# A change to a kernel

A Trainium2 kernel in raw Bass for eight cores. Each change is traced through the code before it is run; then its result is given, and at the end why.

## The inputs

The reference program's inputs, by name, type and shape, before any split over the cores:

~~~text
L0_attn_x: float32 [16, 2048, 1024]
L0_attn_Wk: float32 [1024, 1024]
L0_attn_Wq: float32 [1024, 1024]
L0_attn_Wv: float32 [1024, 1024]
L0_attn_Wo: float32 [1024, 1024]
L0_attn_bo: float32 [1024]
L0_ffn_w1: float32 [4096, 1024]
L0_ffn_conv_w: float32 [4096, 1, 3]
L0_ffn_conv_b: float32 [4096]
L0_ffn_w2: float32 [1024, 4096]
~~~

## The kernel

This version passes the check below. Parts that the changes do not touch are left out, as marked.

~~~python
import numpy as np
import ml_dtypes
import concourse.bass as bass
import concourse.mybir as mybir
from concourse.bass_utils import run_bass_kernel_spmd
F32 = mybir.dt.float32
BF16 = mybir.dt.bfloat16
I16 = mybir.dt.int16
FP8 = mybir.dt.float8e4
ALU = mybir.AluOpType
AF = mybir.ActivationFunctionType
AX = mybir.AxisListType
C_RND = 1.5 * 2.0 ** 23
N_CORES = 8
NSEQ = 2
L = 2048
NB = L // 128
TT = 512
NT = L // TT
NTB = TT // 128
NG = NSEQ * NT
D = 1024
KC = 8
NPAIR = 8
M = 64
GRP = L // M
DH = 4096
NHC = 32
ITERS = 6
EPS_LN = 1e-5
NPC = 16
LAG = 3
BF = ml_dtypes.bfloat16
MAX_GROUPS = ((0, 8), (8, 16), (16, 24), (24, 30), (30, 32))
MAX_AFTER = {g[1] - 1: i for i, g in enumerate(MAX_GROUPS)}
A_FROM, A_TO = 2, 25
def a_slots(hc):
    n = A_TO - A_FROM
    lo, hi = hc - A_FROM, hc - A_FROM + 1
    if hc < A_FROM or hc >= A_TO:
        return range(0)
    return range(lo * NHC // n, hi * NHC // n)
class Own:
    def __init__(self, eng, sem):
        self.eng = eng
        self.sem = sem
        self.n = 0
    def inc(self, ins):
        ins.then_inc(self.sem, 1)
        self.n += 1
        return self.n
    def wait(self, n=None):
        self.eng.wait_ge(self.sem, self.n if n is None else n)
class Kernel:
    def __init__(self):
# ... lines 56 to 63 left out
            def _(sp):
                self.sp_program(sp)
            @block.tensor
            def _(pe):
                self.pe_program(pe)
            @block.vector
            def _(ve):
                self.dve_program(ve)
            @block.scalar
            def _(ac):
                self.act_program(ac)
            @block.gpsimd
            def _(gp):
                self.gp_program(gp)
    def dram(self, name, shape, dt, kind="Internal"):
        return self.nc.dram_tensor(name, list(shape), dt, kind=kind).ap()
    def inp(self, name, shape, dt):
        return self.dram(name, shape, dt, kind="ExternalInput")
    def host_const(self, name, arr, dt):
        self.hosts[name] = arr
        return self.inp(name, arr.shape, dt)
# ... lines 85 to 103 left out
        self.xq_sp = self.dram("xq_sp", [NG, 128, KC, TT], BF16)
# ... lines 105 to 108 left out
    def on_chip(self):
        nc = self.nc
        def sb(name, f, dt):
            return nc.alloc_sbuf_tensor(name, [128, f], dt).ap()
        hx = self.hx = sb("hx", 16384, F32)
        ag = self.ag = sb("ag", 8192, F32)
        wr = self.wr = sb("wr", 16384, F32)
        rs = self.rs = sb("rs", 10760, F32)
        self.pb = [nc.alloc_psum_tensor("pb%d" % i, [128, 512], F32).ap()
# ... lines 118 to 124 left out
        self.cw2 = sb("cw2_sb", 3 * NHC, F32)
        self.cb = sb("cb_sb", NHC, F32)
# ... lines 127 to 134 left out
        def c(i, n=1):
            return cell[:, i:i + n]
# ... lines 137 to 159 left out
        self.sc2 = [c(184, 4), c(188, 4)]
        self.xnT = hx[:, 0:8192].bitcast(BF16)
        self.v = hx[:, 8192:16384].bitcast(BF16)
        self.a1 = ag[:, 0:4096].bitcast(BF16)
        self.a3 = ag[:, 4096:8192].bitcast(BF16)
# ... lines 165 to 190 left out
        self.pP = rs[:, 5120:5632]
        self.u = rs[:, 5632:6144]
        self.y = rs[:, 6144:6656]
        self.blk = rs[:, 6656:6784]
        self.p3 = rs[:, 6912:7936].bitcast(BF16)
        self.p3t = rs[:, 7936:8960].bitcast(BF16)
        self.w1f = wr[:, 0:8192].bitcast(FP8)
        self.w2f = wr[:, 8192:16384].bitcast(FP8)
        self.h2q = ag.bitcast(BF16)
        self.hb = [rs[:, 0:514], rs[:, 516:1030]]
        self.accA = [rs[:, 1032:1544], rs[:, 1544:2056]]
        self.accB = rs[:, 2056:2568]
        self.macc = rs[:, 2568:3080]
        self.qa = [rs[:, 3080 + i * 256:3336 + i * 256].bitcast(I16)
                   for i in (0, 1)]
        self.xa = [rs[:, 3592 + i * 512:4104 + i * 512] for i in range(4)]
        self.invbc = [rs[:, 5640 + i * 512:6152 + i * 512] for i in (0, 1)]
        self.xq = [rs[:, 6664 + i * 2048:8712 + i * 2048].bitcast(BF16)
                   for i in (0, 1)]
    def h2s(self, i):
        return self.hx[:, i * 512:(i + 1) * 512]
    def semaphores(self):
        names = """own_dve own_gp bar const ones blk bo
        w_v w_q w_k w_kt w_qt w_o inv_st inv_ld
        x_ld0 x_ld1 x_ld2 ln_mv ln_rstd ln_xn ln_z ln_rd ln_q ln_tx ln_tq ln_ex
        ln_eq ln_seam xl xq_st v_ps v_ev0 v_ev1
        xlb ql_ps kl_ps qbd kbd kl_ev s2_ps s2_nm s2_exp x2_ev xt_ps xt_ev c_ps
        w0_ps w0_ev u_ev0 w2_ps w2_ev w2_dv w34_ps w_nx p_nx u_ps u_ev
        a3_ps a3_ev0 a3_ev1 a1_ps a1_ev0 a1_ev1
        l3_ps l3_mx l3_nm p3_exp p3_tp p3_cp o_ps o_ev zt_ps zt_ev g_ps g_ev0
        g_ev1
        l_ps l_nm l_exp l_sm l_tp l_cp a_ps xb_ld0 xb_ld1 xb_bo xa_add xa_st0
        xa_st1
        wa_ld0 wa_ld1 wa_abs tot_ps wsc wt_ld0 wt_ld1 wt_dv wt_st0 wt_st1
        w1_ld w2_ld xq_ld0 xq_ld1 iv_ld0 iv_ld1 h_ps sm_ps h_ev h_edge h_a1 h_a3
        h_si mx m_tp m_dg m_bc q_ti q_cv ya yb ev_a ev_b r_ld0 r_ld1 r_ld2 r_ld3
        o_st0 o_st1 o_st2 o_st3""".split()
        self.S = {n: self.nc.alloc_semaphore(name=n) for n in names}
    def barrier(self, eng, who):
        self.n_bar[who] = self.n_bar.get(who, 0) + 1
        eng.drain().then_inc(self.S["bar"], 1)
        eng.wait_ge(self.S["bar"], 5 * self.n_bar[who])
    def sp_program(self, sp):
        S = self.S
        for dst, src in ((self.idb, self.idb_d), (self.idf, self.idf_d),
                         (self.eye, self.eye_d), (self.cw, self.cw_d),
                         (self.cb, self.cb_d)):
            sp.dma_start(out=dst, in_=src).then_inc(S["const"], 16)
        for b in range(NB + LAG):
            self.sp_ln(sp, 0, b)
# ... lines 241 to 246 left out
        sp.dma_start(out=self.blk, in_=self.blk_d).then_inc(S["blk"], 16)
# ... lines 248 to 266 left out
        sp.dma_start(out=self.blk, in_=self.blk_d).then_inc(S["blk"], 16)
# ... lines 268 to 274 left out
        for i in range(4):
            sp.dma_start(out=self.w1f.bitcast(BF16)[:, i * 4096:(i + 1) * 4096],
                         in_=self.w1_sp[:, i * 4096:(i + 1) * 4096]
                         ).then_inc(S["w1_ld"], 16)
        self.sp_xb_load(sp, 1, 0)
        for i in range(NB + 1):
# ... lines 281 to 288 left out
        for i in range(4):
            sp.dma_start(out=self.w2f.bitcast(BF16)[:, i * 4096:(i + 1) * 4096],
                         in_=self.w2_sp[:, i * 4096:(i + 1) * 4096]
                         ).then_inc(S["w2_ld"], 16)
        self.sp_xa_wait(sp, 1)
        sp.wait_ge(S["inv_st"], 32)
        self.barrier(sp, "sp")
        self.sp_ffn(sp)
    def sp_ln(self, sp, s, b):
        S = self.S
        if b < NB:
            g = s * NB + b
            if g >= 3:
                sp.wait_ge(S["ln_q"], g - 2)
            sp.dma_start(out=self.xt[g % 3],
                         in_=self.x_d[s, b * 128:b * 128 + 128, :]
                         ).then_inc(S["x_ld%d" % (g % 3)], 16)
    def sp_xq_store(self, sp, s, b):
        S = self.S
        if b >= 4 and b % 2 == 0 and (b - 4) // 2 < NB // 2:
            j = (b - 4) // 2
            t, half = divmod(j, 2)
            sp.wait_ge(S["ln_eq"], s * NB + 2 * j + 2)
            sp.dma_start(
                out=self.xq_sp[s * NT + t][:, :, half * 256:half * 256 + 256],
                in_=self.xqst.rearrange("p (kc c) -> p kc c", kc=KC)
            ).then_inc(S["xq_st"], 16)
    def sp_inv(self, sp, s):
        sp.wait_ge(self.S["ln_rd"], NB * (s + 1))
        sp.dma_start(out=self.inv_sp[s].rearrange("b p -> p b"),
                     in_=self.invsx[:, s * NB:(s + 1) * NB],
                     allow_slow_non_contiguous=True).then_inc(self.S["inv_st"], 16)
    def sp_abs_load(self, sp, k):
        S = self.S
        if k >= 2:
            sp.wait_ge(S["wa_abs"], k - 1)
        sp.dma_start(out=self.stg[k % 2], in_=self.weight_piece(k)
                     ).then_inc(S["wa_ld%d" % (k % 2)], 16)
    def weight_piece(self, k):
        if k < NPC:
            kc, half = divmod(k, 2)
            return self.w1_d[kc * 128:(kc + 1) * 128,
                             half * 2048:half * 2048 + 2048]
        k -= NPC
        return self.w2_d[k * 256:k * 256 + 256, :].rearrange(
            "(j p) c -> p j c", p=128)
    def sp_tern_load(self, sp, k):
        S = self.S
        if k >= 2:
            sp.wait_ge(S["wt_st%d" % (k % 2)], 16 * (k // 2))
        else:
            sp.wait_ge(S["wa_abs"], 2 * NPC - 1 + k)
        sp.dma_start(out=self.stg[k % 2], in_=self.weight_piece(k)
                     ).then_inc(S["wt_ld%d" % (k % 2)], 16)
    def sp_tern_store(self, sp, k):
        S = self.S
        dst = self.w1_sp if k < NPC else self.w2_sp
        sp.wait_ge(S["wt_dv"], 2 * (k + 1))
        sp.dma_start(out=dst[:, (k % NPC) * 1024:(k % NPC) * 1024 + 1024
                             ].rearrange("p (h c) -> p h c", h=2),
                     in_=self.stg[k % 2].bitcast(BF16).rearrange(
                         "p (h c) -> p h c", h=2)[:, :, 0:512]
                     ).then_inc(S["wt_st%d" % (k % 2)], 16)
    def sp_xb_load(self, sp, s, i):
        S = self.S
        if i < NB:
            g = s * NB + i
            if g >= 2:
                sp.wait_ge(S["xa_st%d" % (g % 2)], 16 * (g // 2))
            sp.dma_start(out=self.xb[g % 2],
                         in_=self.x_d[s, i * 128:i * 128 + 128, :]
                         ).then_inc(S["xb_ld%d" % (g % 2)], 16)
    def sp_xa_store(self, sp, s, i):
        S = self.S
        if 0 <= i < NB:
            g = s * NB + i
            sp.wait_ge(S["xa_add"], 2 * (g + 1))
            sp.dma_start(out=self.xa_sp[s, i * 128:i * 128 + 128, :],
                         in_=self.xb[g % 2]).then_inc(S["xa_st%d" % (g % 2)], 16)
    def sp_xa_wait(self, sp, s):
        for i in range(2):
            sp.wait_ge(self.S["xa_st%d" % i], 16 * (NB // 2) * (s + 1))
    def sp_xq(self, sp, gt):
        S = self.S
        s, t = divmod(gt, NT)
        if gt >= 2:
            sp.wait_ge(S["h_ps"], NHC * (gt - 1))
        sp.dma_start(out=self.xq[gt % 2].rearrange("p (kc c) -> p kc c", kc=KC),
                     in_=self.xq_sp[gt]).then_inc(S["xq_ld%d" % (gt % 2)], 16)
        if gt >= 2:
            sp.wait_ge(S["h_ev"], NHC * (gt - 1))
        sp.dma_start(
            out=self.invbc[gt % 2],
            in_=self.inv_sp[s, t * NTB:(t + 1) * NTB, :].rearrange(
                "(o b) p -> o (b p)", o=1).broadcast_to([128, TT])
        ).then_inc(S["iv_ld%d" % (gt % 2)], 16)
    def sp_ffn(self, sp):
        S = self.S
        self.sp_xq(sp, 0)
        for s in range(NSEQ):
            for o in (0, 1):
                flat = self.inv_sp[s].rearrange("b p -> (b p)")
                src = flat[512 - o:512 - o + 1025:512].rearrange("(o c) -> o c",
                                                                 o=1)
                sp.dma_start(out=self.invseam[:, s * 6 + o:s * 6 + o + 5:2],
                             in_=src.broadcast_to([128, 3]),
                             allow_slow_non_contiguous=True).then_inc(S["inv_ld"], 16)
        for gt in range(1, NG + 1):
            t = gt - 1
            if gt < NG:
                self.sp_xq(sp, gt)
            if t:
                self.sp_out(sp, t - 1, 1)
            self.sp_res(sp, t, 0)
            self.sp_out(sp, t, 0)
            self.sp_res(sp, t, 1)
        self.sp_out(sp, NG - 1, 1)
        for i in range(4):
            sp.wait_ge(S["o_st%d" % i], 16 * 2 * NG)
    def sp_res(self, sp, gt, half):
        S = self.S
        s, t = divmod(gt, NT)
        for tb in range(NTB):
            n = 2 * gt + half
            if n:
                sp.wait_ge(S["o_st%d" % tb], 16 * n)
            tok = t * TT + tb * 128
            sp.dma_start(out=self.xa[tb],
                         in_=self.xa_sp[s, tok:tok + 128,
                                        half * 512:half * 512 + 512]
                         ).then_inc(S["r_ld%d" % tb], 16)
    def sp_out(self, sp, gt, half):
        S = self.S
        s, t = divmod(gt, NT)
        for tb in range(NTB):
            sp.wait_ge(S["ev_b" if half else "ev_a"], gt * NTB + tb + 1)
            tok = t * TT + tb * 128
            sp.dma_start(out=self.out_d[s, tok:tok + 128,
                                        half * 512:half * 512 + 512],
                         in_=self.xa[tb]).then_inc(S["o_st%d" % tb], 16)
    def pe_program(self, pe):
        S = self.S
# ... lines 431 to 445 left out
    def pe_ln(self, pe, s, b):
        S = self.S
        g = s * NB + b
        pe.wait_ge(S["ln_z"], g + 1)
        if g:
            pe.wait_ge(S["ln_ex"], g)
        for kc in range(KC):
            ins = pe.transpose(self.pbf[5][:, kc * 128:(kc + 1) * 128],
                               self.z2[g % 2][:, kc * 128:(kc + 1) * 128],
# ... lines 455 to 459 left out
        for kc in range(KC):
# ... lines 461 to 464 left out
    def pe_v(self, pe, s, b, half):
        S = self.S
# ... lines 467 to 474 left out
        for kc in range(KC):
# ... lines 476 to 481 left out
    def pe_landmarks(self, pe, s):
        S = self.S
        pb = self.pb
        if s:
            pe.matmul(pb[3][:, 0:2 * NPC], self.ones, self.absacc, start=True,
                      stop=True).then_inc(S["tot_ps"], 1)
        pe.wait_ge(S["xlb"], s + 1)
        for name, slot, bank, sem in (("w_q", 0, 0, "ql_ps"),
# ... lines 490 to 532 left out
        pe.matmul(pb[0], self.blk, self.x2, start=True, stop=True
                  ).then_inc(S["c_ps"], 1)
        pe.wait_ge(S["xt_ev"], s + 1)
        pe.matmul(pb[1], self.blk, self.xT2, start=True, stop=True
                  ).then_inc(S["c_ps"], 1)
# ... lines 538 to 545 left out
    def pe_hop(self, pe, s, it, hop):
        S = self.S
        pb = self.pb
# ... lines 549 to 584 left out
    def pe_third_tp(self, pe, s, pr, q):
        S = self.S
# ... lines 587 to 598 left out
    def pe_third_o(self, pe, s, pr):
        S = self.S
        g = s * NPAIR + pr
        pe.wait_ge(S["p3_cp"], 4 * (g + 1))
        for tb in range(NB):
            ins = pe.matmul(self.pb[7][:, 256:384],
                            self.p3t[:, tb * 128:tb * 128 + 128],
                            self.v[:, tb * D + pr * 128:tb * D + pr * 128 + 128],
                            start=(tb == 0), stop=(tb == NB - 1))
        ins.then_inc(S["o_ps"], 1)
    def pe_third(self, pe, s):
        S = self.S
        pb = self.pb
# ... lines 612 to 668 left out
        for pr in range(NPAIR):
            for h in range(2):
                if pr >= 1:
                    pe.wait_ge(S["g_ev%d" % h], s * NPAIR + pr)
                pe.matmul(pb[5 + h], self.ztbd[:, pr * 128:(pr + 1) * 128],
                          self.slot[0][:, pr * D + h * 512:
                                       pr * D + h * 512 + 512],
                          start=True, stop=True).then_inc(S["g_ps"], 1)
    def pe_first(self, pe, s):
        S = self.S
        pb = self.pb
        for i in range(NB + LAG):
            if i < NB:
                g = s * NB + i
                for h in range(2):
                    if g:
                        pe.wait_ge(S["l_exp"], 2 * (g - 1) + h + 1)
                    for kc in range(KC):
                        ins = pe.matmul(
                            pb[h],
                            self.xnT[:, kc * L + i * 128:kc * L + i * 128 + 128],
                            self.a1[:, kc * D + h * 512:kc * D + h * 512 + 512],
                            start=(kc == 0), stop=(kc == KC - 1))
                    ins.then_inc(S["l_ps"], 1)
            if s == 0 and 2 <= i < NB + 2:
                self.pe_ln(pe, 1, i - 2)
            if s == 0 and i >= LAG:
                self.pe_v(pe, 1, i - LAG, 0)
            if 1 <= i <= NB:
                g = s * NB + i - 1
                pe.wait_ge(S["l_sm"], g + 1)
                if g:
                    pe.wait_ge(S["l_cp"], g)
                for j in range(KC):
                    ins = pe.transpose(self.pbf[2][:, j * 128:(j + 1) * 128],
                                       self.p1[g % 2][:, j * 128:(j + 1) * 128],
                                       self.idb)
                ins.then_inc(S["l_tp"], 1)
            if s == 0 and i >= LAG:
                self.pe_v(pe, 1, i - LAG, 1)
            if 1 <= i <= NB:
# ... lines 710 to 715 left out
                            pb[3 + h], self.s1t[g % 2][:, pr * 128:(pr + 1) * 128],
                            self.g[:, pr * D + h * 512:pr * D + h * 512 + 512],
                            start=(pr == 0), stop=(pr == NPAIR - 1))
                    ins.then_inc(S["a_ps"], 1)
    def pe_ffn(self, pe):
        S = self.S
        pb = self.pb
        pe.wait_ge(S["w1_ld"], 64)
        for gt in range(NG):
            pe.wait_ge(S["xq_ld%d" % (gt % 2)], 16 * (gt // 2 + 1))
            for hc in range(NHC):
                g = gt * NHC + hc
                if g >= 3:
                    pe.wait_ge(S["h_ev"], g - 2)
                for kc in range(KC):
                    ins = pe.matmul(pb[4 + g % 3],
                                    self.w1f[:, kc * DH + hc * 128:
                                             kc * DH + hc * 128 + 128],
                                    self.xq[gt % 2][:, kc * TT:(kc + 1) * TT],
                                    start=(kc == 0), stop=(kc == KC - 1))
                ins.then_inc(S["h_ps"], 1)
                if gt == 0:
                    if hc >= 4:
                        pe.wait_ge(S["h_edge"], hc - 3)
                    for kc in range(KC):
                        ins = pe.matmul(pb[hc % 4][:, 0:12],
                                        self.w1f[:, kc * DH + hc * 128:
                                                 kc * DH + hc * 128 + 128],
                                        self.xqseam[:, kc * 12:kc * 12 + 12],
                                        start=(kc == 0), stop=(kc == KC - 1))
                    ins.then_inc(S["sm_ps"], 1)
                else:
                    for k in a_slots(hc):
                        self.pe_second(pe, gt - 1, 0, k)
            for k in range(NHC):
                if gt:
                    self.pe_second(pe, gt - 1, 1, k)
                if k == 7:
                    pe.wait_ge(S["mx"], gt + 1)
                    for j in range(NTB):
                        ins = pe.transpose(pb[7][:, j * 128:(j + 1) * 128],
                                           self.macc[:, j * 128:(j + 1) * 128],
                                           self.idf)
                    ins.then_inc(S["m_tp"], 1)
                if k == 11:
                    pe.wait_ge(S["m_dg"], gt + 1)
                    pe.matmul(pb[7], self.ones, self.macc, start=True, stop=True
                              ).then_inc(S["m_bc"], 1)
        for half in range(2):
            for k in range(NHC):
                self.pe_second(pe, NG - 1, half, k)
    def pe_second(self, pe, gt, half, hc):
        S = self.S
        if half == 0:
            pe.wait_ge(S["q_cv"], gt * NHC + hc + 1)
            if gt == 0 and hc == 0:
                pe.wait_ge(S["w2_ld"], 64)
                pe.wait_ge(S["h_edge"], NHC)
        for tb in range(NTB):
            if hc == 0 and half:
                pe.wait_ge(S["ev_a"], gt * NTB + tb + 1)
            elif hc == 0 and gt:
                pe.wait_ge(S["ev_b"], (gt - 1) * NTB + tb + 1)
            ins = pe.matmul(self.pb[tb],
                            self.h2q[:, hc * TT + tb * 128:
                                     hc * TT + tb * 128 + 128],
                            self.w2f[:, hc * D + half * 512:
                                     hc * D + half * 512 + 512],
                            start=(hc == 0), stop=(hc == NHC - 1))
        ins.then_inc(S["yb" if half else "ya"], 1)
    def dve_program(self, ve):
        S = self.S
        own = self.dv = Own(ve, S["own_dve"])
        ve.memset(self.crnd_neg, -C_RND)
        ve.memset(self.neghalf, -0.5)
# ... lines 791 to 805 left out
    def dve_ln(self, ve, s, b):
        S, own = self.S, self.dv
# ... lines 808 to 840 left out
        if b >= LAG:
# ... lines 842 to 847 left out
            dst = self.xl.rearrange("p (kc n) -> p kc n", kc=KC)[
                :, :, bb * 4:bb * 4 + 4]
            ve.reduce_sum(dst, src, axis=AX.X).then_inc(S["xl"], 1)
    def dve_v(self, ve, s, b):
        S = self.S
        g = s * NB + b
        ve.wait_ge(S["v_ps"], 2 * g + 2)
        ve.tensor_copy(self.v[:, b * D + 512:b * D + 1024], self.pb[7]
                       ).then_inc(S["v_ev1"], 1)
    def bd(self, dst, h):
        return dst[64 * h:64 * h + 64, :].rearrange(
            "p (pr c) -> p pr c", pr=NPAIR)[:, :, 64 * h:64 * h + 64]
    def v3(self, a):
        return a.rearrange("p (pr m) -> p pr m", pr=NPAIR)
    def dve_landmarks(self, ve, s):
        S, own = self.S, self.dv
        pb, v3 = self.pb, self.v3
# ... lines 865 to 894 left out
        own.inc(ve.reduce_max(self.s2m, v3(pb[2]), axis=AX.X))
# ... lines 896 to 912 left out
        own.inc(ve.reduce_max(self.cmx, v3(pb[0]), axis=AX.X))
        ve.wait_ge(S["c_ps"], 2 * s + 2)
        own.inc(ve.reduce_max(self.rmx, v3(pb[1]), axis=AX.X))
# ... lines 916 to 926 left out
    def dve_a3(self, ve, s, pr):
        S = self.S
        g = s * NPAIR + pr
        ve.wait_ge(S["a3_ps"], 2 * g + 1)
        ve.tensor_copy(self.a3[:, pr * D:pr * D + 512], self.pb[4 + 2 * (pr % 2)]
                       ).then_inc(S["a3_ev0"], 1)
    def w_of(self, i):
        return self.ww.rearrange("p (pr c) -> p pr c", pr=NPAIR)[
            :, :, i * M:(i + 1) * M]
    def w34(self, h, i):
        return self.pb[5 + h].rearrange("p (pr c) -> p pr c", pr=4)[
            :, :, i * M:(i + 1) * M]
    def dve_hop(self, ve, s, it, part):
        S, own = self.S, self.dv
# ... lines 941 to 972 left out
                def q(a):
                    return a[:, hs].rearrange("p (pr m) -> p pr m", pr=4)
# ... lines 975 to 993 left out
    def dve_abs(self, ve, k):
        S = self.S
        ve.wait_ge(S["wa_ld%d" % (k % 2)], 16 * (k // 2 + 1))
        ve.reduce_sum(self.absacc[:, k:k + 1], self.stg[k % 2], axis=AX.X,
                      apply_absolute_value=True).then_inc(S["wa_abs"], 1)
    def dve_tern(self, ve, k):
        S = self.S
# ... lines 1001 to 1011 left out
    def dve_prep(self, ve, s, k):
        if s == 0:
            self.dve_abs(ve, k)
        else:
            self.dve_tern(ve, k)
    def dve_third_cp(self, ve, s, pr, q):
        S = self.S
        g = s * NPAIR + pr
        ve.wait_ge(S["p3_tp"], 4 * g + q + 1)
        if g:
            ve.wait_ge(S["o_ps"], g)
        ve.tensor_copy(self.p3t[:, q * 512:q * 512 + 512], self.pbf[7][:, 0:512]
                       ).then_inc(S["p3_cp"], 1)
    def dve_third_o(self, ve, s, pr):
        S, own = self.S, self.dv
# ... lines 1027 to 1040 left out
        S, own = self.S, self.dv
# ... lines 1042 to 1081 left out
    def a1_of(self, pr, h):
        return self.a1.rearrange("p (kc c) -> p kc c", kc=KC)[
            :, 4 * h:4 * h + 4, pr * 128:(pr + 1) * 128]
    def dve_first(self, ve, s):
        S, own = self.S, self.dv
        pb = self.pb
        for i in range(NB + LAG):
            if i < NB:
                g = s * NB + i
                for h in range(2):
                    ve.wait_ge(S["l_ps"], 2 * g + h + 1)
                    own.inc(ve.reduce_max(self.rm1[h], pb[h], axis=AX.X))
                    own.wait()
                    if g:
# ... lines 1096 to 1100 left out
            if i < NB:
                p1 = self.p1[g % 2].rearrange("p (h m) -> p h m", m=M)
                ve.wait_ge(S["l_exp"], 2 * g + 2)
                own.inc(ve.reduce_sum(self.ssum, p1, axis=AX.X))
                own.wait()
                own.inc(ve.reciprocal(self.srec, self.ssum))
# ... lines 1107 to 1110 left out
                self.dve_prep(ve, s, NPC + i)
            if s == 0 and i >= LAG:
                self.dve_v(ve, 1, i - LAG)
            if 1 <= i <= NB:
                g = s * NB + i - 1
                ve.wait_ge(S["xb_bo"], g + 1)
                for h in range(2):
                    ve.wait_ge(S["a_ps"], 2 * g + h + 1)
                    xb = self.xb[g % 2][:, h * 512:h * 512 + 512]
                    ve.tensor_tensor(xb, pb[3 + h], xb, ALU.add
                                     ).then_inc(S["xa_add"], 1)
    def dve_ffn(self, ve):
        S, own = self.S, self.dv
        pb = self.pb
        zero = self.seam.rearrange("p (hs c) -> p hs c", c=8)[:, :, 0:8:7]
        own.inc(ve.memset(zero, 0.0))
        own.wait()
        ve.wait_ge(S["inv_ld"], 64)
        for gt in range(NG):
            ve.wait_ge(S["iv_ld%d" % (gt % 2)], 16 * (gt // 2 + 1))
            self.dve_scale(ve, gt, 0)
            for hc in range(NHC):
                g = gt * NHC + hc
                h, a = self.hb[hc % 2], self.accA[hc % 2]
                if hc + 1 < NHC:
                    self.dve_scale(ve, gt, hc + 1)
                ve.wait_ge(S["h_edge"], g + 1)
                ve.wait_ge(S["h_a1"], g + 1)
                if g:
                    ve.wait_ge(S["h_a3"], g)
                own.inc(ve.scalar_tensor_tensor(
                    self.accB, h[:, 0:TT], self.cw2[:, 3 * hc:3 * hc + 1], a,
                    ALU.mult, ALU.add))
                own.wait()
                ve.scalar_tensor_tensor(
                    a, h[:, 2:TT + 2], self.cw2[:, 3 * hc + 2:3 * hc + 3],
                    self.accB, ALU.mult, ALU.add).then_inc(S["h_a3"], 1)
                if hc >= 2 and hc - 2 in MAX_AFTER:
                    self.dve_max(ve, gt, MAX_AFTER[hc - 2])
                if gt and hc == A_TO + 1:
                    self.dve_out(ve, gt - 1, 0)
            self.dve_max(ve, gt, len(MAX_GROUPS) - 1)
            self.dve_quant(ve, gt)
            if gt:
                self.dve_out(ve, gt - 1, 1)
        self.dve_out(ve, NG - 1, 0)
        self.dve_out(ve, NG - 1, 1)
    def dve_scale(self, ve, gt, hc):
        S, own = self.S, self.dv
        g = gt * NHC + hc
        s, t = divmod(gt, NT)
        h = self.hb[hc % 2]
        ve.wait_ge(S["h_ps"], g + 1)
        if g >= 2:
            ve.wait_ge(S["h_a1"], g - 1)
            ve.wait_ge(S["h_a3"], g - 1)
        ve.tensor_tensor(h[:, 1:TT + 1], self.pb[4 + g % 3],
                         self.invbc[gt % 2], ALU.mult).then_inc(S["h_ev"], 1)
        if gt == 0:
            ve.wait_ge(S["sm_ps"], hc + 1)
            own.inc(ve.tensor_tensor(
                self.seam[:, hc * 16:hc * 16 + 16].rearrange(
                    "p (s c) -> p s c", s=2)[:, :, 1:7],
                self.pb[hc % 4][:, 0:12].rearrange(
                    "p (s c) -> p s c", s=2), self.invseam.rearrange(
                    "p (s c) -> p s c", s=2), ALU.mult))
            own.wait()
        c = hc * 16 + s * 8 + 2 * t
        ve.tensor_copy(h[:, 0:TT + 2:TT + 1], self.seam[:, c:c + 2]
                       ).then_inc(S["h_edge"], 1)
    def dve_max(self, ve, gt, i):
        S, own = self.S, self.dv
        lo, hi = MAX_GROUPS[i]
        ve.wait_ge(S["h_si"], gt * NHC + hi)
        ve.wait_ge(S["h_a3"], gt * NHC + min(hi + 2, NHC))
        src = self.hx[:, lo * 512:hi * 512].rearrange("p (n c) -> p c n",
                                                      n=hi - lo)
        if i == 0:
            if gt:
                ve.wait_ge(S["m_bc"], gt)
            own.inc(ve.tensor_reduce(self.macc, src, AX.X, ALU.max,
                                     apply_absolute_value=True))
            own.wait()
            return
        own.inc(ve.tensor_reduce(self.accB, src, AX.X, ALU.max,
                                 apply_absolute_value=True))
        own.wait()
        ins = ve.tensor_tensor(self.macc, self.macc, self.accB, ALU.max)
        if i == len(MAX_GROUPS) - 1:
            ins.then_inc(S["mx"], 1)
            ve.wait_ge(S["mx"], gt + 1)
        else:
            own.inc(ins)
            own.wait()
    def dve_quant(self, ve, gt):
        S, own = self.S, self.dv
        ve.wait_ge(S["m_tp"], gt + 1)
        own.inc(ve.reduce_max(self.qmax, self.pb[7].rearrange(
            "p (j c) -> p j c", j=NTB), axis=AX.X, apply_absolute_value=True))
        own.wait()
        own.inc(ve.tensor_scalar(self.cl2, self.qmax, 1e-5, None, ALU.max))
        own.wait()
        own.inc(ve.reciprocal(self.r2, self.cl2))
        own.wait()
        own.inc(ve.tensor_scalar(self.s127, self.r2, 127.0, None, ALU.mult))
        own.wait()
        ve.tensor_tensor(
            self.macc.rearrange("p (j c) -> p j c", j=NTB),
            self.idf[:, None, :].broadcast_to([128, NTB, 128]),
            self.s127[:, :, None].broadcast_to([128, NTB, 128]), ALU.mult
        ).then_inc(S["m_dg"], 1)
        own.inc(ve.tensor_scalar(self.sc2[gt % 2], self.cl2, 1.0 / 127.0,
                                 self.meanw[:, 1:2], ALU.mult, ALU.mult))
        own.wait()
        ve.wait_ge(S["m_bc"], gt + 1)
        for hc in range(NHC):
            g = gt * NHC + hc
            if g >= 2:
                ve.wait_ge(S["q_cv"], g - 1)
            ve.tensor_tensor(self.qa[hc % 2], self.h2s(hc), self.pb[7], ALU.mult
                             ).then_inc(S["q_ti"], 1)
    def dve_out(self, ve, gt, half):
        S = self.S
        ve.wait_ge(S["yb" if half else "ya"], NHC * (gt + 1))
        for tb in range(NTB):
            ve.wait_ge(S["r_ld%d" % tb], 16 * (2 * gt + half + 1))
            ve.scalar_tensor_tensor(self.xa[tb], self.pb[tb],
                                    self.sc2[gt % 2][:, tb:tb + 1], self.xa[tb],
                                    ALU.mult, ALU.add
                                    ).then_inc(S["ev_b" if half else "ev_a"], 1)
    def act_program(self, ac):
        S = self.S
# ... lines 1243 to 1256 left out
    def act_ln(self, ac, s, b):
        S = self.S
# ... lines 1259 to 1272 left out
        if 1 <= b <= NB:
# ... lines 1274 to 1277 left out
            ac.activation(self.xqb[g % 2], self.xt[g % 3], AF.Identity,
                          bias=self.crnd_neg).then_inc(S["ln_q"], 1)
        if 2 <= b <= NB + 1:
            g = s * NB + b - 2
# ... lines 1282 to 1293 left out
            elif bb % 4 == 3 and bb != NB - 1:
                j = s * 6 + 2 * (bb // 4) + 1
                ac.copy(seam[:, :, j:j + 1], src[:, :, 127:128]
                        ).then_inc(S["ln_seam"], 1)
            ac.copy(st[:, :, o:o + 128], src).then_inc(S["ln_eq"], 1)
    def act_v(self, ac, s, b):
        S = self.S
        g = s * NB + b
        ac.wait_ge(S["v_ps"], 2 * g + 1)
        ac.copy(self.v[:, b * D:b * D + 512], self.pb[7]
                ).then_inc(S["v_ev0"], 1)
    def act_landmarks(self, ac, s):
        S = self.S
# ... lines 1307 to 1318 left out
    def act_hop(self, ac, s, it, part):
        S = self.S
        k = s * ITERS + it
        if part == 0:
            ac.wait_ge(S["w2_ps"], k + 1)
            if it:
                ac.wait_ge(S["w34_ps"], k)
                ac.wait_ge(S["w2_dv"], k)
            ac.copy(self.w_of(1), self.v3(self.pb[4])).then_inc(S["w2_ev"], 1)
        else:
            ac.wait_ge(S["u_ps"], k + 1)
            ac.copy(self.u, self.pb[5]).then_inc(S["u_ev"], 1)
    def act_third(self, ac, s):
        S = self.S
        hop = 0
        for pr in range(NPAIR):
            g = s * NPAIR + pr
            for n4 in range(4):
                if hop < 3 * ITERS and hop % 3 != 1:
                    self.act_hop(ac, s, hop // 3, hop % 3)
                hop += 1
            ac.wait_ge(S["l3_nm"], g + 1)
            for n4 in range(4):
                if g:
                    ac.wait_ge(S["p3_tp"], 4 * (g - 1) + n4 + 1)
                if g >= 2 and n4 == 0:
                    ac.wait_ge(S["o_ev"], 2 * (g - 1))
                ac.activation(self.p3[:, n4 * 512:n4 * 512 + 512], self.pb[n4],
                              AF.Exp, bias=self.nmax3,
                              accum_out=self.rs3[g % 2][:, n4:n4 + 1]
                              ).then_inc(S["p3_exp"], 1)
# ... lines 1350 to 1357 left out
    def act_first(self, ac, s):
        S = self.S
        for i in range(NB + LAG):
            if i < NB:
                g = s * NB + i
                for h in range(2):
                    ac.wait_ge(S["l_nm"], 2 * g + h + 1)
                    if g >= 2 and h == 0:
                        ac.wait_ge(S["l_tp"], g - 1)
                    ac.activation(self.p1[g % 2][:, h * 512:h * 512 + 512],
                                  self.pb[h], AF.Exp, bias=self.nm1[h]
                                  ).then_inc(S["l_exp"], 1)
            if s == 0:
# ... lines 1371 to 1373 left out
            if 1 <= i <= NB:
                g = s * NB + i - 1
                ac.wait_ge(S["l_tp"], g + 1)
                if g >= 2:
                    ac.wait_ge(S["a_ps"], 2 * (g - 1))
                ac.copy(self.s1t[g % 2], self.pbf[2]).then_inc(S["l_cp"], 1)
    def act_ffn(self, ac):
        S = self.S
        for gt in range(NG):
            self.act_centre(ac, gt, 0)
            for hc in range(NHC):
                g = gt * NHC + hc
                if hc + 1 < NHC:
                    self.act_centre(ac, gt, hc + 1)
                ac.wait_ge(S["h_a3"], g + 1)
                ac.activation(self.h2s(hc), self.accA[hc % 2], AF.Silu
                              ).then_inc(S["h_si"], 1)
            for hc in range(NHC):
                g = gt * NHC + hc
                ac.wait_ge(S["q_ti"], g + 1)
                if gt:
                    ac.wait_ge(S["yb"], (gt - 1) * NHC + hc + 1)
                ac.copy(self.h2q[:, hc * TT:(hc + 1) * TT], self.qa[hc % 2]
                        ).then_inc(S["q_cv"], 1)
    def act_centre(self, ac, gt, hc):
        S = self.S
        g = gt * NHC + hc
        ac.wait_ge(S["h_ev"], g + 1)
        if g >= 2:
            ac.wait_ge(S["h_si"], g - 1)
        ac.activation(self.accA[hc % 2], self.hb[hc % 2][:, 1:TT + 1],
                      AF.Identity, bias=self.cb[:, hc:hc + 1],
                      scale=self.cw2[:, 3 * hc + 1:3 * hc + 2]
                      ).then_inc(S["h_a1"], 1)
    def gp_program(self, gp):
        S = self.S
        own = self.gv = Own(gp, S["own_gp"])
        self.gp_weight(gp, "Wv", self.slot[2], "w_v")
        self.gp_weight(gp, "Wq", self.slot[0], "w_q")
        self.gp_weight(gp, "Wk", self.slot[1], "w_k")
        gp.wait_ge(S["ones"], 1)
        for b in range(NB + LAG):
            self.gp_ln(gp, 0, b)
            if b == 4:
                self.gp_weight(gp, "WkT", self.a1, "w_kt")
        self.barrier(gp, "gp")
        for s in range(NSEQ):
            if s:
                gp.wait_ge(S["ql_ps"], s + 1)
                self.gp_weight(gp, "WkT", self.slot[0], "w_kt")
            gp.wait_ge(S["kl_ps"], s + 1)
            self.gp_weight(gp, "WqT", self.slot[1], "w_qt")
            if s == 0:
                gp.wait_ge(S["ql_ps"], 1)
            else:
                gp.wait_ge(S["a3_ps"], 2 * NPAIR * (s + 1))
            self.gp_weight(gp, "Wo", self.slot[0], "w_o")
            self.barrier(gp, "gp")
            gp.dma_start(out=self.bo_bc, in_=self.bo_d.broadcast_to([128, D])
                         ).then_inc(S["bo"], 16)
            gp.wait_ge(S["bo"], 16 * (s + 1))
            if s == 0:
                self.gp_weight(gp, "Wq", self.slot[0], "w_q")
                self.gp_weight(gp, "Wk", self.slot[1], "w_k")
            for i in range(NB + LAG):
                if s == 0:
                    self.gp_ln(gp, 1, i)
                if i < NB:
                    g = s * NB + i
                    gp.wait_ge(S["xb_ld%d" % (g % 2)], 16 * (g // 2 + 1))
                    gp.tensor_tensor(self.xb[g % 2], self.xb[g % 2], self.bo_bc,
                                     ALU.add).then_inc(S["xb_bo"], 1)
            self.barrier(gp, "gp")
    def gp_weight(self, gp, name, dst, sem):
        gp.dma_start(out=dst.rearrange("p (k c) -> p k c", k=8),
                     in_=self.w_d[name].rearrange("(k p) c -> p k c", p=128)
                     ).then_inc(self.S[sem], 16)
    def gp_ln(self, gp, s, b):
        S, own = self.S, self.gv
        if b < NB:
            g = s * NB + b
            gp.wait_ge(S["ln_mv"], g + 1)
            own.inc(gp.tensor_scalar(self.vareps[g % 2], self.mv[g % 2][:, 1:2],
                                     EPS_LN, None, ALU.add))
            own.wait()
            if g >= 2:
# ... lines 1460 to 1463 left out
def _host_prep(inputs):
    def f(name):
        return np.asarray(inputs[name], dtype=np.float32)
    x = np.ascontiguousarray(f("L0_attn_x"))
    conv_w = f("L0_ffn_conv_w")
# ... lines 1469 to 1471 left out
    for hc in range(NHC):
# ... lines 1473 to 1487 left out
    }
    return x, base
def kernel(**inputs):
    x, base = _host_prep(inputs)
    k = Kernel()
    in_maps = []
    for c in range(N_CORES):
        m = dict(base)
        m.update(k.hosts)
        m["x"] = np.ascontiguousarray(x[c * NSEQ:(c + 1) * NSEQ])
        in_maps.append(m)
    res = run_bass_kernel_spmd(k.nc, in_maps, core_ids=list(range(N_CORES)))
    out = np.concatenate([np.asarray(r["out"]) for r in res.results], axis=0)
    return out.astype(np.float32)
~~~

## The check

Each version is built for the chip and then run in the instruction-level simulator with its race detector on. The run must end, and the outputs must be finite and agree with the reference within bounds. A version can fail by a data race, a semaphore race, a deadlock, NaN or inf, wrong values, a read of memory that it has not written, or a refusal by the build. The simulator fills memory that was never written with NaN and refuses most reads of bytes that still belong to an earlier tile. The race detector takes semaphore waits and drains, with what follows from them, as order. Queue order serves between TensorE's matmuls and transposes, except in the row-tile case below; on another engine it does not order a compute instruction's write after an earlier compute instruction's read, whatever the distance. It also counts as data races, when nothing orders them, two engines on one PSUM bank and 32-partition quadrant, reads included; two matmuls from different row tiles of one tiling mode into one bank and quadrant; and two Pool instructions in which different Q7 cores both read or both write the same 16 partitions, the cores being counted from each operand's start partition. A wait on an engine's compute instruction covers its earlier compute instructions. Most reads of SBUF or PSUM bytes last written under another tensor's name are refused, padding included.

## Change 1, to the kernel above

~~~diff
--- before.py
+++ after.py
@@ -31,8 +31,6 @@
 NPC = 16
 LAG = 3
 BF = ml_dtypes.bfloat16
-MAX_GROUPS = ((0, 8), (8, 16), (16, 24), (24, 30), (30, 32))
-MAX_AFTER = {g[1] - 1: i for i, g in enumerate(MAX_GROUPS)}
 A_FROM, A_TO = 2, 25
 def a_slots(hc):
     n = A_TO - A_FROM
@@ -197,16 +195,16 @@
         self.w1f = wr[:, 0:8192].bitcast(FP8)
         self.w2f = wr[:, 8192:16384].bitcast(FP8)
         self.h2q = ag.bitcast(BF16)
-        self.hb = [rs[:, 0:514], rs[:, 516:1030]]
-        self.accA = [rs[:, 1032:1544], rs[:, 1544:2056]]
-        self.accB = rs[:, 2056:2568]
-        self.macc = rs[:, 2568:3080]
-        self.qa = [rs[:, 3080 + i * 256:3336 + i * 256].bitcast(I16)
+        self.hb = [rs[:, i * 514:(i + 1) * 514] for i in range(3)]
+        self.accA = [rs[:, 1542 + i * 512:2054 + i * 512] for i in range(3)]
+        self.accB = [rs[:, 3078 + i * 512:3590 + i * 512] for i in (0, 1)]
+        self.macc = rs[:, 4102:4614]
+        self.absb = [rs[:, 4614 + i * 512:5126 + i * 512] for i in (0, 1)]
+        self.qa = [rs[:, 5638 + i * 256:5894 + i * 256].bitcast(I16)
                    for i in (0, 1)]
-        self.xa = [rs[:, 3592 + i * 512:4104 + i * 512] for i in range(4)]
-        self.invbc = [rs[:, 5640 + i * 512:6152 + i * 512] for i in (0, 1)]
-        self.xq = [rs[:, 6664 + i * 2048:8712 + i * 2048].bitcast(BF16)
-                   for i in (0, 1)]
+        self.xa = [rs[:, 6150 + i * 512:6662 + i * 512] for i in range(4)]
+        self.invbc = rs[:, 8198:8710]
+        self.xq = rs[:, 8710:10758].bitcast(BF16)
     def h2s(self, i):
         return self.hx[:, i * 512:(i + 1) * 512]
     def semaphores(self):
@@ -222,8 +220,8 @@
         l_ps l_nm l_exp l_sm l_tp l_cp a_ps xb_ld0 xb_ld1 xb_bo xa_add xa_st0
         xa_st1
         wa_ld0 wa_ld1 wa_abs tot_ps wsc wt_ld0 wt_ld1 wt_dv wt_st0 wt_st1
-        w1_ld w2_ld xq_ld0 xq_ld1 iv_ld0 iv_ld1 h_ps sm_ps h_ev h_edge h_a1 h_a3
-        h_si mx m_tp m_dg m_bc q_ti q_cv ya yb ev_a ev_b r_ld0 r_ld1 r_ld2 r_ld3
+        w1_ld w2_ld xq_ld iv_ld h_ps sm_ps h_ev h_edge h_a1 h_a3
+        h_t1 h_p2 h_si h_ab h_mx m_tp m_dg m_bc q_ti q_cv ya yb ev_a ev_b r_ld0 r_ld1 r_ld2 r_ld3
         o_st0 o_st1 o_st2 o_st3""".split()
         self.S = {n: self.nc.alloc_semaphore(name=n) for n in names}
     def barrier(self, eng, who):
@@ -371,17 +369,17 @@
     def sp_xq(self, sp, gt):
         S = self.S
         s, t = divmod(gt, NT)
-        if gt >= 2:
-            sp.wait_ge(S["h_ps"], NHC * (gt - 1))
-        sp.dma_start(out=self.xq[gt % 2].rearrange("p (kc c) -> p kc c", kc=KC),
-                     in_=self.xq_sp[gt]).then_inc(S["xq_ld%d" % (gt % 2)], 16)
-        if gt >= 2:
-            sp.wait_ge(S["h_ev"], NHC * (gt - 1))
+        if gt:
+            sp.wait_ge(S["h_ps"], NHC * gt)
+        sp.dma_start(out=self.xq.rearrange("p (kc c) -> p kc c", kc=KC),
+                     in_=self.xq_sp[gt]).then_inc(S["xq_ld"], 16)
+        if gt:
+            sp.wait_ge(S["h_ev"], NHC * gt)
         sp.dma_start(
-            out=self.invbc[gt % 2],
+            out=self.invbc,
             in_=self.inv_sp[s, t * NTB:(t + 1) * NTB, :].rearrange(
                 "(o b) p -> o (b p)", o=1).broadcast_to([128, TT])
-        ).then_inc(S["iv_ld%d" % (gt % 2)], 16)
+        ).then_inc(S["iv_ld"], 16)
     def sp_ffn(self, sp):
         S = self.S
         self.sp_xq(sp, 0)
@@ -393,15 +391,15 @@
                 sp.dma_start(out=self.invseam[:, s * 6 + o:s * 6 + o + 5:2],
                              in_=src.broadcast_to([128, 3]),
                              allow_slow_non_contiguous=True).then_inc(S["inv_ld"], 16)
-        for gt in range(1, NG + 1):
-            t = gt - 1
-            if gt < NG:
-                self.sp_xq(sp, gt)
+        self.sp_xq(sp, 1)
+        for t in range(NG):
             if t:
                 self.sp_out(sp, t - 1, 1)
             self.sp_res(sp, t, 0)
             self.sp_out(sp, t, 0)
             self.sp_res(sp, t, 1)
+            if t + 2 < NG:
+                self.sp_xq(sp, t + 2)
         self.sp_out(sp, NG - 1, 1)
         for i in range(4):
             sp.wait_ge(S["o_st%d" % i], 16 * 2 * NG)
@@ -722,7 +720,7 @@
         pb = self.pb
         pe.wait_ge(S["w1_ld"], 64)
         for gt in range(NG):
-            pe.wait_ge(S["xq_ld%d" % (gt % 2)], 16 * (gt // 2 + 1))
+            pe.wait_ge(S["xq_ld"], 16 * (gt + 1))
             for hc in range(NHC):
                 g = gt * NHC + hc
                 if g >= 3:
@@ -731,7 +729,7 @@
                     ins = pe.matmul(pb[4 + g % 3],
                                     self.w1f[:, kc * DH + hc * 128:
                                              kc * DH + hc * 128 + 128],
-                                    self.xq[gt % 2][:, kc * TT:(kc + 1) * TT],
+                                    self.xq[:, kc * TT:(kc + 1) * TT],
                                     start=(kc == 0), stop=(kc == KC - 1))
                 ins.then_inc(S["h_ps"], 1)
                 if gt == 0:
@@ -751,7 +749,7 @@
                 if gt:
                     self.pe_second(pe, gt - 1, 1, k)
                 if k == 7:
-                    pe.wait_ge(S["mx"], gt + 1)
+                    pe.wait_ge(S["h_mx"], 31 * (gt + 1))
                     for j in range(NTB):
                         ins = pe.transpose(pb[7][:, j * 128:(j + 1) * 128],
                                            self.macc[:, j * 128:(j + 1) * 128],
@@ -1127,29 +1125,24 @@
         own.wait()
         ve.wait_ge(S["inv_ld"], 64)
         for gt in range(NG):
-            ve.wait_ge(S["iv_ld%d" % (gt % 2)], 16 * (gt // 2 + 1))
+            ve.wait_ge(S["iv_ld"], 16 * (gt + 1))
             self.dve_scale(ve, gt, 0)
             for hc in range(NHC):
                 g = gt * NHC + hc
-                h, a = self.hb[hc % 2], self.accA[hc % 2]
+                h, a = self.hb[g % 3], self.accA[g % 3]
                 if hc + 1 < NHC:
                     self.dve_scale(ve, gt, hc + 1)
                 ve.wait_ge(S["h_edge"], g + 1)
                 ve.wait_ge(S["h_a1"], g + 1)
-                if g:
-                    ve.wait_ge(S["h_a3"], g)
-                own.inc(ve.scalar_tensor_tensor(
-                    self.accB, h[:, 0:TT], self.cw2[:, 3 * hc:3 * hc + 1], a,
-                    ALU.mult, ALU.add))
-                own.wait()
                 ve.scalar_tensor_tensor(
-                    a, h[:, 2:TT + 2], self.cw2[:, 3 * hc + 2:3 * hc + 3],
-                    self.accB, ALU.mult, ALU.add).then_inc(S["h_a3"], 1)
-                if hc >= 2 and hc - 2 in MAX_AFTER:
-                    self.dve_max(ve, gt, MAX_AFTER[hc - 2])
+                    a, h[:, 0:TT], self.cw2[:, 3 * hc:3 * hc + 1], a, ALU.mult,
+                    ALU.add).then_inc(S["h_t1"], 1)
+                if hc >= 3:
+                    self.dve_max(ve, gt, hc - 2)
                 if gt and hc == A_TO + 1:
                     self.dve_out(ve, gt - 1, 0)
-            self.dve_max(ve, gt, len(MAX_GROUPS) - 1)
+            self.dve_max(ve, gt, NHC - 2)
+            self.dve_max(ve, gt, NHC - 1)
             self.dve_quant(ve, gt)
             if gt:
                 self.dve_out(ve, gt - 1, 1)
@@ -1159,13 +1152,12 @@
         S, own = self.S, self.dv
         g = gt * NHC + hc
         s, t = divmod(gt, NT)
-        h = self.hb[hc % 2]
+        h = self.hb[g % 3]
         ve.wait_ge(S["h_ps"], g + 1)
-        if g >= 2:
-            ve.wait_ge(S["h_a1"], g - 1)
-            ve.wait_ge(S["h_a3"], g - 1)
-        ve.tensor_tensor(h[:, 1:TT + 1], self.pb[4 + g % 3],
-                         self.invbc[gt % 2], ALU.mult).then_inc(S["h_ev"], 1)
+        if g >= 3:
+            ve.wait_ge(S["h_a3"], g - 2)
+        ve.tensor_tensor(h[:, 1:TT + 1], self.pb[4 + g % 3], self.invbc,
+                         ALU.mult).then_inc(S["h_ev"], 1)
         if gt == 0:
             ve.wait_ge(S["sm_ps"], hc + 1)
             own.inc(ve.tensor_tensor(
@@ -1178,30 +1170,14 @@
         c = hc * 16 + s * 8 + 2 * t
         ve.tensor_copy(h[:, 0:TT + 2:TT + 1], self.seam[:, c:c + 2]
                        ).then_inc(S["h_edge"], 1)
-    def dve_max(self, ve, gt, i):
-        S, own = self.S, self.dv
-        lo, hi = MAX_GROUPS[i]
-        ve.wait_ge(S["h_si"], gt * NHC + hi)
-        ve.wait_ge(S["h_a3"], gt * NHC + min(hi + 2, NHC))
-        src = self.hx[:, lo * 512:hi * 512].rearrange("p (n c) -> p c n",
-                                                      n=hi - lo)
-        if i == 0:
-            if gt:
-                ve.wait_ge(S["m_bc"], gt)
-            own.inc(ve.tensor_reduce(self.macc, src, AX.X, ALU.max,
-                                     apply_absolute_value=True))
-            own.wait()
-            return
-        own.inc(ve.tensor_reduce(self.accB, src, AX.X, ALU.max,
-                                 apply_absolute_value=True))
-        own.wait()
-        ins = ve.tensor_tensor(self.macc, self.macc, self.accB, ALU.max)
-        if i == len(MAX_GROUPS) - 1:
-            ins.then_inc(S["mx"], 1)
-            ve.wait_ge(S["mx"], gt + 1)
-        else:
-            own.inc(ins)
-            own.wait()
+    def dve_max(self, ve, gt, hc):
+        S = self.S
+        n = gt * (NHC - 1) + hc - 1
+        ve.wait_ge(S["h_ab"], gt * NHC + hc + 1)
+        if hc > 1:
+            ve.wait_ge(S["h_mx"], n)
+        ve.tensor_tensor(self.macc, self.macc, self.absb[hc % 2], ALU.max
+                         ).then_inc(S["h_mx"], 1)
     def dve_quant(self, ve, gt):
         S, own = self.S, self.dv
         ve.wait_ge(S["m_tp"], gt + 1)
@@ -1380,14 +1356,11 @@
     def act_ffn(self, ac):
         S = self.S
         for gt in range(NG):
-            self.act_centre(ac, gt, 0)
             for hc in range(NHC):
-                g = gt * NHC + hc
-                if hc + 1 < NHC:
-                    self.act_centre(ac, gt, hc + 1)
-                ac.wait_ge(S["h_a3"], g + 1)
-                ac.activation(self.h2s(hc), self.accA[hc % 2], AF.Silu
-                              ).then_inc(S["h_si"], 1)
+                self.act_right(ac, gt, hc)
+                if hc:
+                    self.act_silu(ac, gt, hc - 1)
+            self.act_silu(ac, gt, NHC - 1)
             for hc in range(NHC):
                 g = gt * NHC + hc
                 ac.wait_ge(S["q_ti"], g + 1)
@@ -1395,16 +1368,31 @@
                     ac.wait_ge(S["yb"], (gt - 1) * NHC + hc + 1)
                 ac.copy(self.h2q[:, hc * TT:(hc + 1) * TT], self.qa[hc % 2]
                         ).then_inc(S["q_cv"], 1)
-    def act_centre(self, ac, gt, hc):
+    def act_silu(self, ac, gt, hc):
         S = self.S
         g = gt * NHC + hc
-        ac.wait_ge(S["h_ev"], g + 1)
+        ac.wait_ge(S["h_a3"], g + 1)
+        ac.activation(self.h2s(hc), self.accA[g % 3], AF.Silu
+                      ).then_inc(S["h_si"], 1)
+        ac.wait_ge(S["h_si"], g + 1)
+        if hc == 0:
+            if gt:
+                ac.wait_ge(S["m_bc"], gt)
+            dst = self.macc
+        else:
+            dst = self.absb[hc % 2]
+            if hc >= 3:
+                ac.wait_ge(S["h_mx"], gt * (NHC - 1) + hc - 2)
+        ac.activation(dst, self.h2s(hc), AF.Abs).then_inc(S["h_ab"], 1)
+    def act_right(self, ac, gt, hc):
+        S = self.S
+        g = gt * NHC + hc
+        ac.wait_ge(S["h_edge"], g + 1)
         if g >= 2:
-            ac.wait_ge(S["h_si"], g - 1)
-        ac.activation(self.accA[hc % 2], self.hb[hc % 2][:, 1:TT + 1],
-                      AF.Identity, bias=self.cb[:, hc:hc + 1],
-                      scale=self.cw2[:, 3 * hc + 1:3 * hc + 2]
-                      ).then_inc(S["h_a1"], 1)
+            ac.wait_ge(S["h_a3"], g - 1)
+        ac.activation(self.accB[g % 2], self.hb[g % 3][:, 2:TT + 2], AF.Copy,
+                      scale=self.cw2[:, 3 * hc + 2:3 * hc + 3]
+                      ).then_inc(S["h_p2"], 1)
     def gp_program(self, gp):
         S = self.S
         own = self.gv = Own(gp, S["own_gp"])
@@ -1444,6 +1432,25 @@
                     gp.tensor_tensor(self.xb[g % 2], self.xb[g % 2], self.bo_bc,
                                      ALU.add).then_inc(S["xb_bo"], 1)
             self.barrier(gp, "gp")
+        for g in range(NG * NHC):
+            if g % NHC == 0:
+                self.gp_centre(gp, g)
+            if g % NHC + 1 < NHC:
+                self.gp_centre(gp, g + 1)
+            gp.wait_ge(S["h_t1"], g + 1)
+            gp.wait_ge(S["h_p2"], g + 1)
+            gp.tensor_tensor(self.accA[g % 3], self.accA[g % 3],
+                             self.accB[g % 2], ALU.add).then_inc(S["h_a3"], 1)
+    def gp_centre(self, gp, g):
+        S = self.S
+        hc = g % NHC
+        gp.wait_ge(S["h_ev"], g + 1)
+        if g >= 3:
+            gp.wait_ge(S["h_si"], g - 2)
+        gp.tensor_scalar(self.accA[g % 3], self.hb[g % 3][:, 1:TT + 1],
+                         self.cw2[:, 3 * hc + 1:3 * hc + 2],
+                         self.cb[:, hc:hc + 1], ALU.mult, ALU.add
+                         ).then_inc(S["h_a1"], 1)
     def gp_weight(self, gp, name, dst, sem):
         gp.dma_start(out=dst.rearrange("p (k c) -> p k c", k=8),
                      in_=self.w_d[name].rearrange("(k p) c -> p k c", p=128)
~~~

### Trace

1. The diff, in order.
 - `MAX_GROUPS` and `MAX_AFTER` go.
 - The FFN views of `rs` are recut: three `hb`, three `accA`, two `accB`, `macc`, new `absb`, `qa`, `xa`, one `invbc`, one `xq`.
 - Semaphores: `xq_ld0/1`, `iv_ld0/1`, `mx` go; `xq_ld`, `iv_ld`, `h_t1`, `h_p2`, `h_ab`, `h_mx` come.
 - `sp_xq` and `sp_ffn`: single-slot loads, reordered.
 - `pe_ffn`: waits on `xq_ld` and `h_mx`.
 - `dve_ffn`, `dve_scale`, `dve_max`: left tap in place on `accA`, per-chunk maximum.
 - ACT: `act_silu` (Silu then Abs), `act_right` (Copy with scale into `accB`).
 - Pool: a new loop with `gp_centre` and the final add.

2. Space in `rs` (10760 columns). `hb` 0–1542, `accA` 1542–3078, `accB` 3078–4102, `macc` 4102–4614, `absb` 4614–5638, `qa` 5638–6150, `xa` 6150–8198, `invbc` 8198–8710, `xq` 8710–10758. The ranges abut and end 2 columns short. The old layout spanned the same range apart from two-column gaps, and a five-engine barrier precedes the phase. Semaphores rise by one, to fewer than 150.

3. One `xq` slot: can a load overwrite live data, or can two DMAs blur one semaphore? `sp.wait_ge(S["h_ps"], NHC * gt)` passes after the last matmul of gt-1 that reads `xq`, and PE had waited `xq_ld >= 16*gt` before that. So no second load is in flight while a wait on the first is pending. `iv_ld` works likewise: `h_ev >= 32*gt` follows DVE's wait, and `h_ev` sits on the instruction that reads `invbc`. The Trainium skill's DMA page warns against two in-flight DMAs on one semaphore; here the count is met before each reissue.

4. SP order: does it cycle? SP issues xq(0), then xq(1) after h_ps=32 and h_ev=32. At t=0 it does res(0,0), then out(0,0), which waits on `ev_a`. DVE makes that at gt=1, hc=26, and xq(1) is already loaded. Next come res(0,1) and xq(2), which needs counts 64 from gt=1's loop; neither needs SP further. At t=1, out(0,1) needs `ev_b` from the end of gt=1, for which res(0,1) was issued. At t=5 xq(7) is the last. For middle t, res(t,0) precedes DVE's dve_out(t,0) in gt=t+1, whose xq was issued in iteration t-1. No cycle here.

5. `hb[g % 3]`: DVE rewrites it under `h_a3 >= g-2`, the Pool add of g-3. That add waited `h_t1 >= g-2` and `h_p2 >= g-2`, so the left-tap and right-tap reads of g-3 are over, and the centre read of g-3 is an earlier Pool instruction. For g=3 the value is 1: add(0). For g=32 it is 30: add(29), slot 2, matching 29%3=2 and 32%3=2. The removed `h_a1` wait is therefore covered.

6. Reads of `hb`: `gp_centre` reads columns 1–512 after `h_ev >= g+1`. `act_right` reads 2–513 after `h_edge >= g+1`, whose instruction follows the scaling one on DVE. The left tap reads 0–511 after DVE's own `h_edge` wait. The edge copy writes columns 0 and 513, disjoint from the centre's.

7. `accA[g % 3]`: `gp_centre` waits `h_si >= g-2`, Silu of g-3, its last reader. The left tap waits `h_a1 >= g+1`. The add waits `h_t1` and `h_p2 >= g+1`; Silu waits `h_a3 >= g+1`. Does Pool-to-Pool lack order between centre(g) and add(g)? `h_t1` follows `h_a1`, so the semaphore chain covers it, as the skill's GPSIMD page asks; every operand also starts at partition 0, so each core keeps its partitions.

8. `accB[g % 2]`: `act_right` waits `h_a3 >= g-1` from g=2, the add of g-2. For g=2 the value is 1. Both slots are written before any add.

9. `absb` and `macc` counts: max runs for hc=1..31, at loop hc=3..31 for 1..29, then 30 and 31. Thus 31 per gt, and `h_mx` after max(hc) is 31*gt+hc. Abs(hc) for hc>=3 waits 31*gt+hc-2, the max of the same slot. Max(hc>1) waits 31*gt+hc-1, its predecessor. Max(1) waits `h_ab >= 32*gt+2`, covering Abs(0), which wrote `macc`, and Abs(1).

10. Across gt: Abs(1) and Abs(2) write `absb` with no `h_mx` wait. Could they hit max(31) and max(30) of the previous gt? Abs(0) waited `m_bc >= gt`; PE reached that after `h_mx >= 31*gt`. The same wait puts the transposes and the broadcast matmul's read of `macc` before Abs(0)'s write. In `dve_quant` the diagonal write to `macc` follows `m_tp`, hence all maxima, even though DVE's wait on `mx` is gone.

11. `hx` chunks: Abs reads after `h_si >= g+1`, a self-wait. Quantisation reads after max(31), whose `h_ab` covers every Silu. The next gt's Silu over chunks that Abs read on the same queue is ordered through `h_ab`, DVE, `q_ti` and ACT's own `q_ti` waits. For PSUM, `pb[7]`'s transposes wait on `h_mx`, after DVE's earlier `q_ti` reads of that bank.

12. Deadlock over three engines, middle trip hc=10. DVE: scale(11) needs add(8); left(10) needs centre(10); max(8) needs Abs(8). Pool: centre(10) comes before add(9) and needs scale(10) and Silu(7). ACT: right(10) needs edge(10) and add(8); Silu(9) needs add(9); Abs(9) needs max(7), issued in DVE trip 9. Everything points to earlier work. First trips: DVE scale(0), scale(1), left(0); Pool centre(0), centre(1), add(0), with right(0) unblocked. Last: centre(32) is issued at g=32, after add(31), and needs `h_si >= 30`; DVE leaves max(31) once Abs(31) is done, which needs max(29) in trip 31. Nothing waits backwards.

13. Legality: Pool `tensor_scalar` takes fp32 `[128,1]` scalars and SBUF operands only, no PSUM. `AF.Copy` with a per-partition scale is new; the skill gives scale as immediate or pointer operand but notes special Copy operand handling in the back end, which leaves a small doubt. Abs and Copy are in every table set, the skill says. `cw2` and `cb` are now read by Pool; their writers are partly unseen (`dve_program`, `sp_program`), but Pool comes after the barriers and after `h_ev`.

14. Arithmetic: centre*w+b, left tap in place, right tap added: the same three-tap sum. Maximum of absolute values over 32 chunks is unchanged.

15. No fault follows. The riskiest new access is Abs(1)/Abs(2) writing `absb` across gt, closed by `ac.wait_ge(S["m_bc"], gt)`. The remaining doubt is the Copy scale operand at build. A pass is expected.

Verdict before the run: it passes the check (chance of passing: 86 in 100).

### Result

The version passed the check. It also gave the right result on a Trainium2 chip.

## Why change 1 passed

A near version deadlocked:

~~~text
DeadlockException: Deadlock detected!
simulate(): machine quiescent with 5 timeline(s) still parked — deadlock:
  Core 0: DVE waits for ACT, ACT waits for PL, PL waits for DVE.
  Core 0: DVE is stuck at I-14277 (EventSemaphore, just before kernel.py:1179): h_ab (Sem213) is 31 and must be >= 32. ACT I-18516 (Activation, kernel.py:1386) would add 1, but comes 4 instructions after I-18512, where ACT is stuck; 224 more instructions would add to it.
[cut]
~~~

From that version to this one:

~~~diff
--- before.py
+++ after.py
@@ -1433,7 +1433,8 @@
                                      ALU.add).then_inc(S["xb_bo"], 1)
             self.barrier(gp, "gp")
-        self.gp_centre(gp, 0)
         for g in range(NG * NHC):
-            if g + 1 < NG * NHC:
+            if g % NHC == 0:
+                self.gp_centre(gp, g)
+            if g % NHC + 1 < NHC:
                 self.gp_centre(gp, g + 1)
             gp.wait_ge(S["h_t1"], g + 1)
~~~

The place most likely to break was the start of each 32-chunk group in Pool's new loop. `gp_centre(gp, 32)` waits `h_ev >= 33`. DVE raises that count only by scaling chunk 32, after the first group's last maximum and its quantisation. That maximum waits `h_ab >= 32`, so it needs Abs of chunk 31. Abs follows Silu of chunk 31, which waits `h_a3 >= 32`, Pool's add of chunk 31.

The passing loop keeps this open: at g = 31, `if g % NHC + 1 < NHC:` is false, so add 31 goes out first. Centre 32 is issued at g = 32 by `if g % NHC == 0:`.

The near version used `if g + 1 < NG * NHC:`, which puts centre 32 before add 31 in Pool's program. Its message shows the resulting ring. DVE is stuck with `h_ab` at 31 of 32. Abs I-18516 comes 4 instructions after I-18512, where ACT is stuck: counted through `act_silu`, that is the `h_a3` wait. ACT waits for PL and PL for DVE. The message does not print Pool's instruction, so centre 32's `h_ev` wait is read from the code. The rule is from code and message: an engine held at a wait issues nothing behind it.

The trace in hindsight. Step 12 decided it: "centre(32) is issued at g=32, after add(31)" is exactly what the near version reversed. It names only `h_si >= 30` for that centre and leaves out `h_ev >= 33`, the wait that would close the ring.

The last sentence of step 8 is false: "Both slots are written before any add". Add 0 waits only `h_p2 >= 1`, so the second `accB` slot may still be unwritten; it is harmless, since add g reads only slot g % 2, covered by `h_p2 >= g + 1`.

Step 13 rested partly on left-out writers of `cw2` and on a doubt about Copy with a pointer scale. The simulator and chip passes settle both for this kernel.

To carry over. When a loop that issues the next item's first stage ahead of the current item's last stage moves to another engine, check the group boundary: the next group's first wait must not depend on the last stage queued behind it.
